# A change to a kernel

A Trainium2 kernel in raw Bass. Each change is traced through the code before it is run; then its result is given, and at the end why.

## The inputs

From the reference program:

~~~python
kernel_name = 'mk_seq_preln_d4_jaxref_r8_15c01c'
~~~

The reference program's inputs, by name, type and shape:

~~~text
L0_attn_x: float32 [8, 512, 128]
L0_attn_norm_w: float32 [128]
L0_attn_in_proj_w: float32 [512, 128]
L0_attn_out_proj_w: float32 [128, 256]
L0_attn_conv_w_f: float32 [256, 1, 4]
L0_attn_conv_b_f: float32 [256]
L0_attn_xproj_w_f: float32 [40, 256]
L0_attn_dtproj_w_f: float32 [256, 8]
L0_attn_dtproj_b_f: float32 [256]
L0_attn_A_log_f: float32 [256, 16]
L0_attn_D_f: float32 [256]
L0_attn_conv_w_b: float32 [256, 1, 4]
L0_attn_conv_b_b: float32 [256]
L0_attn_xproj_w_b: float32 [40, 256]
L0_attn_dtproj_w_b: float32 [256, 8]
L0_attn_dtproj_b_b: float32 [256]
L0_attn_A_log_b: float32 [256, 16]
L0_attn_D_b: float32 [256]
L0_ffn_gate_w: float32 [16, 128]
L0_ffn_gate_b: float32 [16]
L0_ffn_We1: float32 [16, 128, 64]
L0_ffn_be1: float32 [16, 64]
L0_ffn_We2: float32 [16, 64, 128]
L0_ffn_be2: float32 [16, 128]
L0_ffn_We3: float32 [16, 128, 64]
L0_ffn_be3: float32 [16, 64]
L0_ffn_ws1: float32 [128, 128]
L0_ffn_bs1: float32 [128]
L0_ffn_ws2: float32 [128, 128]
L0_ffn_bs2: float32 [128]
L0_ffn_ws3: float32 [128, 128]
L0_ffn_bs3: float32 [128]
L1_attn_Wq: float32 [128, 1024]
L1_attn_Wk: float32 [128, 1024]
L1_attn_Wv: float32 [128, 1024]
L1_attn_Wo: float32 [1024, 128]
L1_attn_rel_bias_table: float32 [32, 16]
L1_ffn_W: float32 [128, 128]
L1_ffn_b: float32 [128]
L1_ffn_R: float32 [8, 128]
L1_ffn_A: float32 [8, 16, 128]
L1_ffn_B: float32 [8, 128, 16]
L2_attn_W_qkv: float32 [384, 128]
L2_attn_W_o: float32 [128, 128]
L2_ffn_Wq: float32 [128, 128]
L2_ffn_bq: float32 [128]
L2_ffn_Wk: float32 [128, 128]
L2_ffn_bk: float32 [128]
L2_ffn_Wv: float32 [128, 128]
L2_ffn_bv: float32 [128]
L2_ffn_Wo: float32 [128, 128]
L2_ffn_bo: float32 [128]
L2_ffn_Wg: float32 [128, 8]
L2_ffn_bg: float32 [8]
L2_ffn_W1: float32 [8, 128, 512]
L2_ffn_b1: float32 [8, 512]
L2_ffn_W2: float32 [8, 512, 128]
L2_ffn_b2: float32 [8, 128]
L2_ffn_g1: float32 [128]
L2_ffn_be1: float32 [128]
L2_ffn_g2: float32 [128]
L2_ffn_be2: float32 [128]
L3_attn_W_qkv: float32 [384, 128]
L3_attn_W_o: float32 [128, 128]
L3_attn_W_LTM: float32 [16, 8, 8]
L3_attn_V_gs: float32 [16]
L3_attn_V_T0: float32 [16]
L3_attn_beta_tau: float32 [16]
L3_attn_beta_gm: float32 [16]
L3_attn_C_ch: float32 [16]
L3_attn_gamma: float32 [16]
L3_attn_alpha_ppd: float32 [1]
L3_attn_IC_threshold: float32 [1]
L3_ffn_Wg: float32 [8, 128]
L3_ffn_W1: float32 [8, 256, 128]
L3_ffn_b1: float32 [8, 256]
L3_ffn_A1: float32 [8, 16, 128]
L3_ffn_B1: float32 [8, 256, 16]
L3_ffn_W2: float32 [8, 128, 256]
L3_ffn_b2: float32 [8, 128]
L3_ffn_A2: float32 [8, 16, 256]
L3_ffn_B2: float32 [8, 128, 16]
L3_ffn_W3: float32 [8, 256, 128]
L3_ffn_b3: float32 [8, 256]
L3_ffn_A3: float32 [8, 16, 128]
L3_ffn_B3: float32 [8, 256, 16]
~~~

## The kernel

This version passes the check below. Parts that the changes do not touch are left out, as marked.

~~~python
from contextlib import ExitStack
import numpy as np
import concourse.bass as bass
from concourse import mybir
ALU = mybir.AluOpType
ACT = mybir.ActivationFunctionType
F32 = mybir.dt.float32
BF16 = mybir.dt.bfloat16
AX = mybir.AxisListType
P = 128
D = 128
SEQ = 512
NJ = SEQ // P
# ... lines 14 to 21 left out
H = 16
DK = 64
TW = SEQ + P * (NJ - 1)
HD = 8
HS = 64
SPLITS = 6
SK = SPLITS * HD
SM = SK + 3
# ... lines 30 to 35 left out
NG = H * HD * HD // P
class Chain:
    def __init__(self, eng, sem):
        self.eng, self.sem, self.n = eng, sem, 0
    def __call__(self, ins):
        self.n += 1
        ins.then_inc(self.sem, 1)
        self.eng.wait_ge(self.sem, self.n)
class Pieces:
    pass
def bass_mk_seq(nc, x, cols_f, cols_b, wf, wb, lora, lora_cols, onehot, table, out):
# ... lines 47 to 63 left out
    BANKS = top.enter_context(nc.psum_tensor("BANKS", [P, 8, 512], F32))
    PS = [BANKS[:, i, :] for i in range(8)]
    ident = W("ident")
    ident_b = WBF("ident_b")
    bias_dram = nc.dram_tensor("bias_line", [H, 1024], F32, kind="Internal").ap()
    tiles = "p (j d) -> p j d"
    class Stage:
# ... lines 71 to 74 left out
        def sb(self, name, shape, dt=F32, scope=None):
            return sbt(scope or self.ctx, f"{self.name}_{name}", shape, dt)
        def sem(self, name):
            s = self.ctx.enter_context(nc.semaphore(f"{self.name}_{name}"))
            self.sems[name] = s
            return s
# ... lines 81 to 92 left out
    def norm_tiles(st, tag, src, dst, dst_t, rms=False, gain_t=None, gain=None, shift=None, extra=None,
                   transposed=True):
        ch, normed = st.sem(f"{tag}_chain"), st.sem(f"{tag}_normed")
        turned, evac = st.sem(f"{tag}_turned"), st.sem(f"{tag}_evac")
        shifted, rooted = st.sem(f"{tag}_shifted"), st.sem(f"{tag}_rooted")
        sq = XT if rms else None
        with nc.Block() as block:
# ... lines 100 to 104 left out
            def _(dve):
                link = Chain(dve, ch)
# ... lines 107 to 121 left out
                for j in range(NJ):
# ... lines 123 to 127 left out
                    if gain is not None:
# ... lines 129 to 132 left out
                if extra is not None:
                    dve.wait_ge(normed, NJ)
                    extra(link)
            if transposed:
                @block.tensor
                def _(pe):
                    for j in range(NJ):
                        pe.wait_ge(normed, j + 1)
                        nc.tensor.transpose(PS[7][:, j * P:(j + 1) * P], dst[:, j, :], ident).then_inc(turned, 1)
                @block.scalar
                def _(act):
                    act.wait_ge(turned, NJ)
                    if gain_t is not None:
                        nc.scalar.activation(dst_t[:, :], PS[7][:, :], ACT.Copy, scale=gain_t).then_inc(evac, 1)
                    else:
                        nc.scalar.copy(dst_t[:, :], PS[7][:, :]).then_inc(evac, 1)
# ... lines 149 to 161 left out
    def gates(st, src_t, w_gate, E, comb, comb_t, bias=None, grouped_bias=None, eps=None):
# ... lines 163 to 166 left out
        ch, logits, shifted = st.sem("gchain"), st.sem("logits"), st.sem("shifted")
        exped, combed, turned, moved = st.sem("exped"), st.sem("combed"), st.sem("gturned"), st.sem("gmoved")
# ... lines 169 to 172 left out
        def turn(pe):
            pe.wait_ge(combed, 1)
            for j in range(NJ):
                last = nc.tensor.transpose(PS[7][0:E, j * P:(j + 1) * P], comb[:, j, :], ident)
            last.then_inc(turned, 1)
# ... lines 178 to 180 left out
        def move(act):
            act.wait_ge(turned, 1)
            nc.scalar.copy(comb_t[0:E, :], PS[7][0:E, :]).then_inc(moved, 1)
        def weights(dve, beside=lambda i: None):
            link = Chain(dve, ch)
# ... lines 186 to 188 left out
            if bias is not None:
                link(V.tensor_tensor(lg[:, :, :], raw, bc(bias.unsqueeze(1), [P, NJ, E]), ALU.add))
# ... lines 191 to 195 left out
            link(V.tensor_reduce(m1[:, :], ex[:, :, :], AX.X, ALU.add))
            link(V.reciprocal(m1[:, :], m1[:, :]))
            link(V.tensor_tensor(ex[:, :, :], ex[:, :, :], bc(m1[:, :].unsqueeze(2), [P, NJ, E]), ALU.mult))
            beside(0)
            score = ex
            if grouped_bias is not None:
                link(V.tensor_tensor(lg[:, :, :], ex[:, :, :], bc(grouped_bias.unsqueeze(1), [P, NJ, E]), ALU.add))
                q = lg[:, :, :].rearrange("p j (g k) -> p j g k", k=4)
                t = [t4[:, i, :, :] for i in range(6)]
                V.tensor_tensor(t[0], q[:, :, :, 0], q[:, :, :, 1], ALU.max)
                V.tensor_tensor(t[1], q[:, :, :, 0], q[:, :, :, 1], ALU.min)
                V.tensor_tensor(t[2], q[:, :, :, 2], q[:, :, :, 3], ALU.max)
                link(V.tensor_tensor(t[3], q[:, :, :, 2], q[:, :, :, 3], ALU.min))
                V.tensor_tensor(t[4], t[0], t[2], ALU.max)
                V.tensor_tensor(t[5], t[0], t[2], ALU.min)
                link(V.tensor_tensor(t[1], t[1], t[3], ALU.max))
                link(V.tensor_tensor(t[5], t[5], t[1], ALU.max))
                link(V.tensor_tensor(t[4], t[4], t[5], ALU.add))
                top2_mask(link, t[4], t[0], 4, big1, big2, rank[:, :, 0:4])
                link(V.tensor_scalar(t[1], t[0], 1.0, BIG, ALU.subtract, ALU.mult))
                link(V.tensor_tensor(q, q, bc(t[1].unsqueeze(3), [P, NJ, 4, 4]), ALU.add))
                score = lg
            beside(1)
            top2_mask(link, score[:, :, :], mask[:, :, :], E, big1, big2, rank[:, :, :])
            if eps is None:
                V.tensor_tensor(comb[:, :, :], ex[:, :, :], mask[:, :, :], ALU.mult).then_inc(combed, 1)
            else:
                link(V.tensor_tensor(ex[:, :, :], ex[:, :, :], mask[:, :, :], ALU.mult))
                link(V.tensor_reduce(m1[:, :], ex[:, :, :], AX.X, ALU.add))
                if eps:
                    link(V.tensor_scalar(m1[:, :], m1[:, :], eps, None, ALU.add))
                link(V.reciprocal(m1[:, :], m1[:, :]))
                V.tensor_tensor(comb[:, :, :], ex[:, :, :], bc(m1[:, :].unsqueeze(2), [P, NJ, E]),
                                ALU.mult).then_inc(combed, 1)
            beside(2)
        pieces = Pieces()
# ... lines 232 to 252 stand in the diff
            order += [("S", s)] * (s < N) + [("T", s - LAG)] * (0 <= s - LAG)
        slot = {item: n % RING for n, item in enumerate(order)}
        def bank_free(pe, item):
            n = order.index(item)
            if n >= RING:
                kind, i = order[n - RING]
                pe.wait_ge(maxed if kind == "S" else exped, i + 1)
        def span(kind, i):
            tile = i % PER // 2
            if not causal:
                return 0, SEQ
            return (0, P * (tile + 1)) if kind == "S" else (P * tile, SEQ)
        def banks(kind, i):
            lo, hi = span(kind, i)
            k = 2 * slot[kind, i]
            return BANKS[:, k:k + 2, lo:hi]
        with nc.Block() as block:
            @block.tensor
            def _(pe):
                def score(kind, i, left, right, later, sem):
                    bank_free(pe, (kind, i))
                    tile = i % PER // 2
                    lo, hi = span(kind, i)
                    out = banks(kind, i)
                    for h in range(2):
                        a = left[HS * h:HS * (h + 1), P * tile:P * (tile + 1)]
                        last = nc.tensor.matmul(out[:, h, :], a, right[HS * h:HS * (h + 1), lo:hi],
                                                start=True, stop=not causal)
                    if causal:
                        for h in range(2):
# ... lines 283 to 295 stand in the diff
                            pe.wait_ge(o_normed, g - 1)
                        view = parts_q[:, :, :].rearrange("p (j r) s -> p j (r s)", j=NJ)
                        bank = PS[7].bitcast(BF16)
                        for pair in range(2):
                            for j in range(NJ):
                                last = nc.tensor.transpose(bank[:, (pair * NJ + j) * P:(pair * NJ + j + 1) * P],
                                                           view[:, j, (2 * g + pair) * P:(2 * g + pair + 1) * P], ident_b)
                        last.then_inc(q_turned, 1)
                    i = s - LAG
                    if 0 <= i < N:
                        g = i // PER
                        if i % PER == 0:
                            pe.wait_ge(q_moved, g + 1)
                        r = 2 * g + i % 2
                        score("T", i, turned[1][:, r, :], qm[:, g % 2, i % 2, :], WBF("later_T"), t_done)
                    i = s - LAG - 2
                    if 0 <= i < N and i % 2:
                        g, kt = i // PER, i % PER // 2
                        pe.wait_ge(exped, i + 1)
                        if kt == 0 and g:
                            pe.wait_ge(o_moved, g)
                        lo = P * kt if causal else 0
                        for h in range(GH):
                            last = nc.tensor.matmul(PS[6][VW * h:VW * (h + 1), lo:], vals[:, kt, GH * g + h, :],
                                                    prob[:, (i - 1 + h // 2) % PR, h % 2, lo:],
                                                    start=(kt == 0), stop=(kt == NJ - 1))
                        last.then_inc(weighed, 1)
                    i = s - LAG - 4
                    if 0 <= i < N and i % PER == PER - 1:
                        g = i // PER
                        pe.wait_ge(o_moved, g + 1)
                        pe.wait_ge(q_moved, min(g + 2, NGR))
                        if g == NGR - 1:
                            pe.wait_ge(o_normed, g)
                        for j in range(NJ):
                            last = nc.tensor.transpose(PS[7][:, j * P:(j + 1) * P], ot[:, g % 2, j * P:(j + 1) * P], ident)
# ... lines 332 to 337 stand in the diff
                        act.wait_ge(q_turned, g + 1)
                        nc.scalar.copy(qm[:, g % 2, :, :].rearrange("p a t -> p (a t)"), PS[7].bitcast(BF16)).then_inc(q_moved, 1)
                    i = s - LAG - 3
                    if 0 <= i < N and i % PER == PER - 1:
                        g = i // PER
                        act.wait_ge(weighed, NJ * (g + 1))
                        if g >= 2:
                            act.wait_ge(o_turned, g - 1)
                        nc.scalar.copy(ot[:, g % 2, :], PS[6]).then_inc(o_moved, 1)
                    i = s - LAG
                    if 0 <= i < N:
                        act.wait_ge(t_done, i + 1)
                        if i >= PR:
                            act.wait_ge(weighed, (i - PR) // 2 + 1)
                        lo, hi = span("T", i)
                        nc.scalar.activation(prob[:, i % PR, :, lo:hi], banks("T", i), ACT.Exp).then_inc(exped, 1)
            @block.vector
            def _(dve):
                V = nc.vector
                link = Chain(dve, ch)
                part = parts_q[:, :, :].rearrange("p (j h) s -> p j h s", j=NJ)
                for s in range(N + LAG + 7):
                    if s < N:
                        g, j = s // PER, s % PER // 2
                        h = GH * g + 2 * (s % 2)
                        dve.wait_ge(s_done, s + 1)
                        V.tensor_reduce(nmax[:, j, h:h + 2], banks("S", s), AX.X, ALU.max, negate=True).then_inc(maxed, 1)
                        if s % PER == PER - 1:
                            dve.wait_ge(maxed, s + 1)
                            m = nmax[:, :, GH * g:GH * (g + 1)]
                            for lvl in range(3):
                                p = part[:, :, GH * g:GH * (g + 1), SK + lvl]
                                ins = V.tensor_copy(p, m)
                                if lvl < 2:
                                    link(ins)
# ... lines 373 to 375 left out
                    if 0 <= i < N and i % PER == PER - 1:
                        g = i // PER
                        dve.wait_ge(o_turned, g + 1)
                        got = PS[7].rearrange("p (j h v) -> p j h v", j=NJ, v=VW)
                        link(V.reciprocal(rden[:, :, :], got[:, :, :, HD]))
                        out = O[:, :, GH * g * HD:GH * (g + 1) * HD].rearrange("p j (h v) -> p j h v", v=HD)
                        V.tensor_tensor(out, got[:, :, :, 0:HD], bc(rden[:, :, :].unsqueeze(3), [P, NJ, GH, HD]),
                                        ALU.mult).then_inc(o_normed, 1)
        held.close()
    with Stage("init") as st:
        ld, ld_b, ld_x, ch = st.sem("ld"), st.sem("ld_b"), st.sem("ld_x"), st.sem("ch")
        fold, folded = st.sem("fold"), st.sem("folded")
        ach, line, lined, stored = st.sem("ach"), st.sem("line"), st.sem("lined"), st.sem("stored")
        LO = st.sb("LO", [R1, lora.shape[1]])
        OH = st.sb("OH", [32, 1024])
        TB = st.sb("TB", [32, H])
        LN = st.sb("LN", [H, 1024])
# ... lines 393 to 395 left out
        with nc.Block() as block:
# ... lines 397 to 422 left out
            def _(pe):
                pe.wait_ge(ld_x, 48)
                for i in range(2):
                    nc.tensor.matmul(PS[6 + i][0:H, :], TB[:, :], OH[:, i * 512:(i + 1) * 512],
                                     start=True, stop=True).then_inc(line, 1)
                for i, (a, b, w) in enumerate(jobs()):
# ... lines 429 to 432 left out
            def _(dve):
                link = Chain(dve, ch)
                V = nc.vector
                for i in range(2):
                    dve.wait_ge(line, i + 1)
                    V.tensor_copy(LN[:, i * 512:(i + 1) * 512], PS[6 + i][0:H, :]).then_inc(lined, 1)
                dve.wait_ge(ld, 128)
                for i, (a, b, w) in enumerate(jobs()):
# ... lines 441 to 448 left out
        T = {n: st.sb(f"m_{n}", [P, NG]) for n in ("v", "a", "e", "l", "sp", "g", "t", "c", "u")}
        dv, da = st.sem("dv"), st.sem("da")
        with nc.Block() as block:
            @block.vector
            def _(dve):
                V = nc.vector
                n = [0]
                def link(ins):
                    ins.then_inc(dv, 1)
                    n[0] += 1
                    dve.wait_ge(dv, n[0])
                t = {k: v[:, :] for k, v in T.items()}
# ... lines 461 to 481 left out
            def _(act):
                t = {k: v[:, :] for k, v in T.items()}
# ... lines 484 to 486 left out
                nc.scalar.activation(t["l"], t["e"], ACT.Ln, bias=1.0).then_inc(da, 1)
# ... lines 488 to 495 left out
    with nc.Fori(0, x.shape[0]) as b:
        with Stage("mamba") as st:
            got = st.sem("got")
# ... lines 499 to 514 left out
            XR = st.sb("XR", [P, NJ, D], scope=short)
            norm_tiles(st, "inner", XN, XR, XT, rms=True, gain_t=W("norm_w"), extra=keep_residual)
            xi = st.sb("xi", [P, 2, ND, SEQ + PAD], scope=short)
            rem = st.sb("rem", [96, SEQ], scope=short)
            soft = st.sb("soft", [P, 2, ND, SEQ], scope=short)
            pr, zr, conv, conved = st.sem("projected"), st.sem("padded"), st.sem("conv"), st.sem("conved")
            zed, xid, rch, silu = st.sem("zed"), st.sem("xid"), st.sem("reversed"), st.sem("silu")
            xpd, xpb, sc, dtd, dpr = (st.sem(n) for n in ("xp_dt", "xp_bc", "bc_chain", "dt_moved", "delta_ps"))
            ab, ex, ln_, wch, dd = (st.sem(n) for n in ("abs", "exp", "ln", "soft_chain", "delta_done"))
            with nc.Block() as block:
# ... lines 525 to 549 left out
                def _(act):
                    def dt_rows(d):
                        act.wait_ge(xpd, d + 1)
                        nc.scalar.copy(dts[0:DTR, d, :], PS[2 + d][0:DTR, :]).then_inc(dtd, 1)
                    for t in range(ND):
                        act.wait_ge(pr, t + 1)
                        nc.scalar.copy(xi[:, 0, t, PAD:], PS[t][:, :]).then_inc(xid, 1)
# ... lines 557 to 572 left out
                    for d in range(2):
                        act.wait_ge(ex, d + 1)
                        nc.scalar.activation(soft[:, d, :, :], du[:, d, :, :], ACT.Ln, bias=1.0).then_inc(ln_, 1)
# ... lines 576 to 631 left out
            b_cast, c_cast, c_cp, dec, drv = st.sem("b_cast"), st.sem("c_cast"), st.sem("c_cp"), st.sem("dec"), st.sem("drv")
            scn, rd, acc, yev = st.sem("scn"), st.sem("rd"), st.sem("acc"), st.sem("yev")
            dud = st.sem("du_done")
            ych, outp, cleared = st.sem("ych"), st.sem("outp"), st.sem("cleared")
            with nc.Block() as block:
# ... lines 637 to 665 left out
                def _(act):
                    for m in range(STEPS):
# ... lines 668 to 678 left out
                        nc.scalar.copy(c_all[:, m % 2, :], PS[2 + m % 2][:, :]).then_inc(c_cp, 1)
# ... lines 680 to 702 left out
                        V.scalar_tensor_tensor(ysum[:, t, :], xc[:, 0, t, :], W("D")[:, t:t + 1], PS[4 + t][:, :],
                                               ALU.mult, ALU.add)
                        link(V.scalar_tensor_tensor(xc[:, 1, t, :], xc[:, 1, t, :], W("D")[:, ND + t:ND + t + 1],
                                                    PS[6 + t][:, :], ALU.mult, ALU.add))
# ... lines 707 to 720 left out
        with Stage("moe0") as st:
# ... lines 722 to 725 left out
            cp3, cp3_t, left = st.sb("cp3", [P, NJ, 96], BF16), st.sb("cp3_t", [96, SEQ], BF16), st.sb("left", [P, NJ, E0])
            s1, s3 = st.sb("s1", [P, 2, SEQ]), st.sb("s3", [P, 2, SEQ])
            g = st.sb("g", [P, NP0 + 1, SEQ])
            zeroed, pch, parted, parts_turned, parts_moved = (
                st.sem(n) for n in ("zeroed", "pch", "parted", "parts_turned", "parts_moved"))
            hid, acted, multiplied, picked, weighed, down, ch = (
                st.sem(n) for n in ("hid", "acted", "multiplied", "picked", "weighed", "down", "ch"))
            order = [NP0] + list(range(NP0))
            with nc.Block() as block:
                @block.tensor
                def _(pe):
# ... lines 737 to 743 left out
                    for i, r in enumerate(order):
# ... lines 745 to 752 left out
                    for j in range(NJ):
                        last = nc.tensor.transpose(PS[7].bitcast(BF16)[0:96, j * P:(j + 1) * P], cp3[:, j, :], ident_b)
                    last.then_inc(parts_turned, 1)
                    pe.wait_ge(parts_moved, 1)
                    gate.turn(pe)
                    for r in range(NP0 + 2):
                        if r < NP0:
                            if r >= 2:
                                pe.wait_ge(weighed, r - 1)
                            nc.tensor.matmul(PS[4 + r % 2], WBF("pick_e", 96)[:, r * P:(r + 1) * P], cp3_t[:, :],
                                             start=True, stop=True).then_inc(picked, 1)
                        if r >= 2:
                            pe.wait_ge(weighed, r - 1)
# ... lines 766 to 772 left out
                def _(act):
                    gate.exponents(act)
                    for i, r in enumerate(order):
# ... lines 776 to 778 left out
                        nc.scalar.activation(s1[:, i % 2, :], PS[i % 2], ACT.Silu, bias=W("be1")[:, r:r + 1])
                        nc.scalar.activation(s3[:, i % 2, :], PS[2 + i % 2], ACT.Identity,
                                             bias=W("be3")[:, r:r + 1]).then_inc(acted, 1)
                    act.wait_ge(parts_turned, 1)
                    nc.scalar.copy(cp3_t[:, :], PS[7].bitcast(BF16)[0:96, 0:SEQ]).then_inc(parts_moved, 1)
                    gate.move(act)
                @block.gpsimd
                def _(pool):
                    nc.gpsimd.memset(cp3[:, :, :], 0.0).then_inc(zeroed, 1)
                    for i, r in enumerate(order):
# ... lines 789 to 791 left out
                def _(dve):
# ... lines 793 to 798 left out
                    for lvl in range(3):
                        part = cp3[:, :, 32 * lvl:32 * lvl + E0]
                        ins = V.tensor_copy(part, src)
                        if lvl < 2:
                            link(ins)
                            link(V.tensor_tensor(left[:, :, :], src, part, ALU.subtract))
                            src = left[:, :, :]
                    ins.then_inc(parted, 1)
                    link = Chain(dve, ch)
                    link(V.tensor_tensor(X[:, :, :], X[:, :, :], bc(W("bs2").unsqueeze(1), [P, NJ, D]), ALU.add))
                    for r in range(NP0):
                        dve.wait_ge(multiplied, r + 2)
                        dve.wait_ge(picked, r + 1)
                        V.tensor_tensor(g[:, r, :], g[:, r, :], PS[4 + r % 2], ALU.mult).then_inc(weighed, 1)
                    dve.wait_ge(down, NP0 + 2)
                    V.tensor_tensor(X[:, :, :], X[:, :, :], PS[6].rearrange(tiles, j=NJ), ALU.add)
        with Stage("attn1") as st:
            norm_tiles(st, "ln", X, XN, XT)
            PAIR = 2 * NJ
            U, NPAIR = H * NJ, H // 2
# ... lines 819 to 821 left out
            qk = st.sb("qk", [P, 2, 2, SEQ])
            vals = st.sb("vals", [P, 2, NJ, 2 * DK])
# ... lines 824 to 829 left out
            toep_ld = [st.sem(f"toep_ld{i}") for i in range(4)]
            made, moved, scored, maxed, exped, inverted, scaled = (
                st.sem(n) for n in ("made", "moved", "scored", "maxed", "exped", "inverted", "scaled"))
            turned, evac, weighed, emptied, projected = (
                st.sem(n) for n in ("turned", "evac", "weighed", "emptied", "projected"))
# ... lines 835 to 841 left out
            with nc.Block() as block:
                @block.sync
                def _(sp):
                    for h in range(H):
# ... lines 846 to 851 left out
                def _(pe):
# ... lines 853 to 865 left out
                    for s in range(U + PROJECT):
                        if s < U:
# ... lines 868 to 873 left out
                            q, k = qk[o:o + DK, r % 2, 0, :], qk[o:o + DK, r % 2, 1, :]
                            nc.tensor.matmul(PS[s % NS_], q[:, j * P:(j + 1) * P], k, start=True, stop=True).then_inc(scored, 1)
                        u = s - TURN
                        if 0 <= u < U:
# ... lines 878 to 883 left out
                            last.then_inc(turned, 1)
                        u = s - WEIGH
                        if 0 <= u < U and u % 2:
# ... lines 887 to 891 left out
                            for kt in range(NJ):
                                for a in range(2):
                                    last = nc.tensor.matmul(PS[5][DK * a:DK * (a + 1), j * P:(j + 1) * P],
                                                            vals[:, r % 2, kt, DK * a:DK * (a + 1)],
                                                            probt[:, (u - 1 + a) % NT_, kt * P:(kt + 1) * P],
                                                            start=(kt == 0), stop=(kt == NJ - 1), skip_group_check=True)
                            last.then_inc(weighed, 1)
# ... lines 899 to 910 left out
                def _(act):
                    def move(r, i):
                        act.wait_ge(made, 3 * r + i + 1)
                        bank = made_bank(r, i)
                        if i == 2:
                            if r >= 2:
                                act.wait_ge(weighed, NJ * (r - 1))
                            nc.scalar.copy(vals[:, r % 2, :, :], bank.rearrange("p (j v) -> p j v", j=NJ)).then_inc(moved, 1)
                        else:
                            dst = qk[:, r % 2, i, :].rearrange("p (j t) -> p j t", j=NJ)
                            nc.scalar.copy(dst if i else dst[:, :, ::-1],
                                           bank.rearrange("p (j t) -> p j t", j=NJ)).then_inc(moved, 1)
                    for i in range(3):
                        move(0, i)
                    for s in range(U + PROJECT):
                        if s < U:
                            act.wait_ge(maxed, s + 1)
                            if s >= NP_:
                                act.wait_ge(turned, s - NP_ + 1)
                            nc.scalar.activation(prob[:, s % NP_, :], biased[:, s % NS_, :], ACT.Exp, bias=nmax[:, s:s + 1],
                                                 scale=-1.0, accum_out=den[:, s:s + 1]).then_inc(exped, 1)
                        u = s - TURN
                        if 0 <= u < U:
                            act.wait_ge(turned, u + 1)
                            if u >= NT_:
                                act.wait_ge(weighed, (u - NT_) // 2 + 1)
                            nc.scalar.copy(probt[:, u % NT_, :], PS[3 + u % 2]).then_inc(evac, 1)
                        u = s - EMPTY + 1
                        if 0 <= u < U and u % PAIR == PAIR - 1:
                            r = u // PAIR
                            act.wait_ge(weighed, NJ * (r + 1))
                            if r >= 2:
                                act.wait_ge(projected, r - 1)
                            nc.scalar.copy(ot[:, r % 2, :].rearrange("p (j t) -> p j t", j=NJ)[:, :, ::-1],
# ... lines 945 to 971 left out
        with Stage("lora1") as st:
# ... lines 973 to 976 left out
            low, gated, tn, ev, dn, ch = (st.sem(n) for n in ("low", "gated", "tn", "ev", "dn", "ch"))
            with nc.Block() as block:
                @block.tensor
                def _(pe):
# ... lines 981 to 983 left out
                                                start=True, stop=True)
                    last.then_inc(low, 1)
                    for j in range(NJ):
                        nc.tensor.matmul(PS[2][:, j * P:(j + 1) * P], XT[:, j * P:(j + 1) * P], W("W_T"),
                                         start=(j == 0), stop=False, skip_group_check=True)
                    pe.wait_ge(gated, 1)
                    for j in range(NJ):
                        last = nc.tensor.transpose(PS[1][:, j * P:(j + 1) * P], gh[:, j, :], ident)
                    last.then_inc(tn, 1)
                    pe.wait_ge(ev, 1)
                    for j in range(NJ):
                        last = nc.tensor.matmul(PS[2][:, j * P:(j + 1) * P], gh_t[:, j * P:(j + 1) * P], W("B1"),
                                                start=False, stop=(j == NJ - 1), skip_group_check=True)
                    last.then_inc(dn, 1)
                @block.vector
                def _(dve):
                    gate.weights(dve)
                    link = Chain(dve, ch)
                    dve.wait_ge(gate.combed, 1)
                    dve.wait_ge(low, 1)
                    for j in range(NJ):
                        last = nc.vector.tensor_tensor(
                            gh[:, j, :].rearrange("p (e r) -> p e r", r=R1),
                            PS[0][:, j * P:(j + 1) * P].rearrange("p (e r) -> p e r", r=R1),
                            bc(comb[:, j, :].unsqueeze(2), [P, E1, R1]), ALU.mult)
                    last.then_inc(gated, 1)
                    link(nc.vector.tensor_tensor(X[:, :, :], X[:, :, :], bc(W("b_1").unsqueeze(1), [P, NJ, D]), ALU.add))
                    dve.wait_ge(dn, 1)
                    nc.vector.tensor_tensor(X[:, :, :], X[:, :, :], PS[2][:, :].rearrange(tiles, j=NJ), ALU.add)
                @block.scalar
                def _(act):
                    gate.exponents(act)
                    act.wait_ge(tn, 1)
                    nc.scalar.copy(gh_t[:, :], PS[1][:, :]).then_inc(ev, 1)
        def rope_attention(st, w_qkv, bias, half, causal, O):
# ... lines 1019 to 1071 stand in the diff
                    link = Chain(dve, ch)
                    if bias is None:
# ... lines 1074 to 1082 stand in the diff
                        if half:
                            v = t[:, :, :].rearrange("p j (h a f) -> p j h a f", a=2, f=HD // 2)
                            return v[:, :, :, 0, :], v[:, :, :, 1, :]
                        v = t[:, :, :].rearrange("p j (h f a) -> p j h f a", a=2, f=HD // 2)
                        return v[:, :, :, :, 0], v[:, :, :, :, 1]
                    x1, x2 = ends(qkv)
                    r1, r2 = ends(rot)
                    shape = [P, NJ, 2 * H, HD // 2]
                    f = "p (j f) -> p j f"
                    cos = bc(W("cos").rearrange(f, j=NJ).unsqueeze(2), shape)
                    sin = bc(W("sin").rearrange(f, j=NJ).unsqueeze(2), shape)
                    t1, t2 = (tmp[:, i, :, :].rearrange("p j (h f) -> p j h f", f=HD // 2) for i in range(2))
                    V.tensor_tensor(t1, x1, cos, ALU.mult)
                    link(V.tensor_tensor(t2, x2, sin, ALU.mult))
                    link(V.tensor_tensor(r1, t1, t2, ALU.subtract))
                    V.tensor_tensor(t1, x1, sin, ALU.mult)
# ... lines 1099 to 1119 stand in the diff
            ot = st.sb(f"{tag}_ot", [P, SEQ])
            with nc.Block() as block:
                @block.tensor
                def _(pe):
                    for j in range(NJ):
                        last = nc.tensor.transpose(PS[0][:, j * P:(j + 1) * P], O[:, j, :], ident)
                    last.then_inc(tn, 1)
                    pe.wait_ge(ev, 1)
                    for j in range(NJ):
                        last = nc.tensor.matmul(PS[1][:, j * P:(j + 1) * P], ot[:, j * P:(j + 1) * P], w_o,
                                                start=True, stop=True)
                    last.then_inc(dn, 1)
                @block.scalar
                def _(act):
                    act.wait_ge(tn, 1)
                    nc.scalar.copy(ot[:, :], PS[0][:, :]).then_inc(ev, 1)
                @block.vector
                def _(dve):
                    link = Chain(dve, ch)
                    if bias is not None:
                        link(nc.vector.tensor_tensor(add_to[:, :, :], add_to[:, :, :], bc(bias.unsqueeze(1), [P, NJ, D]), ALU.add))
                    dve.wait_ge(dn, 1)
                    nc.vector.tensor_tensor(add_to[:, :, :], add_to[:, :, :], PS[1][:, :].rearrange(tiles, j=NJ), ALU.add)
        with Stage("attn2") as st:
            norm_tiles(st, "ln", X, XN, XT)
            O = st.sb("O", [P, NJ, D])
            rope_attention(st, W("qkv2"), None, False, True, O)
            project_back(st, "pb", O, W("o2"), X)
        def experts(st, gate, w_up, w_gate, b_up, b_gate, w_down, b_down, E, tiles_per, func, comb, comb_t, acc):
            n = E * tiles_per
            NB = 2 if w_gate is not None else 4
            a1 = st.sb("a1", [P, 3, SEQ])
            s1 = st.sb("s1", [P, 2, SEQ]) if w_gate is not None else None
            hid, acted, gated, used, weighed, ch = (st.sem(f"x_{k}") for k in ("hid", "acted", "gated", "used", "weighed", "ch"))
            hidden_done = gated if w_gate is not None else acted
            with nc.Block() as block:
                @block.tensor
                def _(pe):
                    def down(i):
                        e, t = i // tiles_per, i % tiles_per
                        pe.wait_ge(hidden_done, i + 1)
                        if t == 0 and e >= 2:
                            pe.wait_ge(weighed, e - 1)
# ... lines 1163 to 1168 left out
                    for i in range(n):
# ... lines 1170 to 1172 left out
                        if w_gate is not None:
# ... lines 1174 to 1178 left out
                        if i == n // 2:
                            gate.turn(pe)
# ... lines 1181 to 1186 left out
                def _(act):
                    gate.exponents(act)
                    for i in range(n):
# ... lines 1190 to 1192 left out
                        if w_gate is None:
                            if i >= 3:
                                act.wait_ge(used, i - 2)
                            nc.scalar.activation(a1[:, i % 3, :], PS[i % NB][:, :], func, bias=b_up[:, i:i + 1]).then_inc(acted, 1)
                        else:
                            if i >= 2:
                                act.wait_ge(gated, i - 1)
                            nc.scalar.activation(s1[:, i % 2, :], PS[i % NB][:, :], func, bias=b_up[:, i:i + 1]).then_inc(acted, 1)
                @block.vector
                def _(dve):
                    V = nc.vector
                    link = Chain(dve, ch)
                    def weigh(e):
# ... lines 1206 to 1209 left out
                        last.then_inc(weighed, 1)
                        dve.wait_ge(weighed, e + 1)
                    def multiply(i):
                        if w_gate is not None:
# ... lines 1214 to 1227 left out
        with Stage("block2") as st0:
            Y = st0.sb("Y", [P, NJ, D])
            with Stage("inner2") as st:
                norm_tiles(st, "ln", X, XN, XT)
                O = st.sb("O", [P, NJ, D])
                rope_attention(st, W("qkv3"), W("bqkv3"), True, False, O)
                project_back(st, "pb", O, W("o3"), XN, bias=W("bo3"))
            norm_tiles(st0, "ln1", XN, Y, XT, gain=W("g1"), shift=W("be1_2"))
            comb, comb_t = st0.sb("comb", [P, NJ, E2]), st0.sb("comb_t", [E2, SEQ])
            gate = gates(st0, XT, W("Wg2"), E2, comb, comb_t, bias=W("bg2"), eps=0.0)
# ... lines 1238 to 1241 left out
        with Stage("memory") as st:
            norm_tiles(st, "ln", X, XN, XT)
            qkv = st.sb("qkv", [P, NJ, 3 * D])
            sq = st.sb("sq", [P, NJ, D])
            mu = st.sb("mu", [P, NJ * H])
            var = st.sb("var", [P, NJ * H])
            root = st.sb("root", [P, NJ * H])
            qkv_t = st.sb("qkv_t", [P, 3, SEQ])
            pj, cp, ch, kn, tn, ev, vsh, vrt = (st.sem(n) for n in ("pj", "cp", "ch", "kn", "tn", "ev", "vsh", "vrt"))
            with nc.Block() as block:
                @block.tensor
                def _(pe):
                    for j in range(NJ):
                        nc.tensor.matmul(PS[j][:, 0:3 * D], XT[:, j * P:(j + 1) * P], W("qkv4"),
                                         start=True, stop=True).then_inc(pj, 1)
                    for n, i in enumerate((0, 2, 1)):
# ... lines 1258 to 1261 left out
                        for j in range(NJ):
                            last = nc.tensor.transpose(PS[4 + n][:, j * P:(j + 1) * P], qkv[:, j, i * D:(i + 1) * D], ident)
                        last.then_inc(tn, 1)
                @block.scalar
                def _(act):
                    for j in range(NJ):
                        act.wait_ge(pj, j + 1)
                        nc.scalar.copy(qkv[:, j, :], PS[j][:, 0:3 * D]).then_inc(cp, 1)
                    act.wait_ge(vsh, 1)
                    nc.scalar.activation(root[:, :], var[:, :], ACT.Sqrt).then_inc(vrt, 1)
                    for n, i in enumerate((0, 2, 1)):
                        act.wait_ge(tn, n + 1)
                        nc.scalar.copy(qkv_t[:, i, :], PS[4 + n][:, :]).then_inc(ev, 1)
                @block.vector
                def _(dve):
                    link = Chain(dve, ch)
                    V = nc.vector
                    dve.wait_ge(cp, NJ)
                    k = qkv[:, :, D:2 * D].rearrange("p j (h f) -> p j h f", f=HD)
                    s4 = sq[:, :, :].rearrange("p j (h f) -> p j h f", f=HD)
                    shape = [P, NJ, H, HD]
# ... lines 1283 to 1285 left out
                    link(V.tensor_scalar(mu[:, :], mu[:, :], 1.0 / HD, None, ALU.mult))
# ... lines 1287 to 1289 left out
                    V.tensor_scalar(var[:, :], var[:, :], 1.0 / HD, EPS, ALU.mult, ALU.add).then_inc(vsh, 1)
# ... lines 1291 to 1302 left out
            reps, vd, hd, sd, gd, summed, yev, dn = (st.sem(n) for n in ("reps", "vd", "hd", "sd", "gd", "summed", "yev", "dn"))
            with nc.Block() as block:
                @block.tensor
                def _(pe):
                    def total(g):
                        pe.wait_ge(gd, g + 1)
                        nc.tensor.matmul(PS[6][:, :], W("sum_e")[:, P - 2 * HD * (g + 1):2 * P - 2 * HD * (g + 1)], red[:, g % 2, :],
# ... lines 1310 to 1327 left out
                def _(act):
# ... lines 1329 to 1335 left out
                    nc.scalar.copy(yt[:, :], PS[6][:, :]).then_inc(yev, 1)
# ... lines 1337 to 1353 left out
        with Stage("moe3") as st:
# ... lines 1355 to 1359 left out
            written = st.sem("written")
# ... lines 1361 to 1366 left out
def constants():
# ... lines 1368 to 1371 left out
    inv = (1.0 / (np.float32(10000.0) ** (np.arange(0, HD, 2, dtype=np.float32) / np.float32(HD)))).astype(np.float32)
    ang = (np.arange(SEQ, dtype=np.float32)[:, None] * inv[None]).astype(np.float32)
    for n, f in (("cos", np.cos), ("sin", np.sin)):
        c[n] = f(ang.astype(np.float64)).reshape(NJ, P, HD // 2).transpose(1, 0, 2).reshape(P, -1)
    pairs = P // HD
    c["sum_e"] = np.pad(np.repeat(np.eye(pairs), HD, axis=0), ((0, 0), (P - pairs, P - pairs)))
    b = {**tri, "ident_b": np.eye(P), "later": np.triu(np.full((P, P), -1e30), 1),
# ... lines 1379 to 1382 left out
    c["rows_d"] = np.repeat(eye, HD, axis=1)
    c["rows_e"] = np.tile(eye.reshape(P, H, 1, HD), (1, 1, HD, 1)).reshape(P, -1)
    return c, b
def relative_buckets():
# ... lines 1387 to 1391 left out
    out = out + np.where(rp < 8, rp, np.minimum(large, nb - 1))
    return (np.arange(32)[:, None] == out[None]).astype(np.float32)
def kernel(**inputs):
# ... lines 1395 to 1400 left out
    def pack(items, index, rows, dtype=np.float32):
        at, parts = 0, []
        for name, a in items:
# ... lines 1404 to 1409 left out
            parts.append(full)
        return np.ascontiguousarray(np.concatenate(parts, 1))
    def rows(v):
        return np.broadcast_to(v.reshape(1, -1), (P, v.size))
    def feat(v):
        return v.reshape(-1, P).T
# ... lines 1416 to 1420 left out
    items += [
        ("norm_w", g[a + "norm_w"][:, None]), ("in_T", g[a + "in_proj_w"].T), ("out_T", down(g[a + "out_proj_w"].T)),
        ("conv_w", np.stack([g[a + "conv_w" + s].reshape(ND, P, KC) for s in both]).transpose(2, 0, 1, 3)),
        ("conv_b", np.stack([g[a + "conv_b" + s].reshape(ND, P) for s in both]).transpose(2, 0, 1)),
        ("xp_bc", np.stack([np.tile(g[a + "xproj_w" + s][DTR:].T.reshape(ND, P, 2 * NS), (1, 1, 3)) for s in both]).transpose(2, 0, 1, 3)),
        ("xp_dt", np.stack([g[a + "xproj_w" + s][:DTR].T.reshape(ND, P, DTR) for s in both]).transpose(2, 0, 1, 3)),
        ("dt_T", np.concatenate([np.concatenate([g[a + "dtproj_w" + s].T, g[a + "dtproj_b" + s][None]], 0) for s in both], 1)),
        ("A", np.stack([g[a + "A_log" + s].reshape(ND, P, NS) for s in both]).transpose(2, 0, 1, 3)),
        ("D", np.stack([g[a + "D" + s].reshape(ND, P) for s in both]).transpose(2, 0, 1)),
        ("gate_T", g[f + "gate_w"].T), ("gate_b", rows(g[f + "gate_b"])),
# ... lines 1431 to 1437 left out
        ("W_T", g[l + "W"].T), ("R_T", g[l + "R"].T), ("A1_T", g[l + "A"].reshape(-1, D).T),
        ("B1", g[l + "B"].transpose(0, 2, 1).reshape(-1, D)), ("b_1", rows(g[l + "b"])),
        ("qkv2", g[m + "W_qkv"].T), ("o2", g[m + "W_o"].T),
# ... lines 1441 to 1446 left out
        ("qkv4", g[t + "W_qkv"].T), ("o4", g[t + "W_o"].T), ("LTM", feat(g[t + "W_LTM"].ravel())),
        ("Wg3", g[k + "Wg"].T), ("W1_3", g[k + "W1"].transpose(2, 0, 1)), ("W3_3", g[k + "W3"].transpose(2, 0, 1)),
# ... lines 1449 to 1451 left out
    for name, key in (("Vgs", "V_gs"), ("VT0", "V_T0"), ("btau", "beta_tau"), ("bgm", "beta_gm"), ("Cch", "C_ch"), ("gam", "gamma")):
        items.append((name, feat(np.repeat(g[t + key], HD * HD))))
# ... lines 1454 to 1468 left out
~~~

## The check

Each version is built for the chip and then run in the instruction-level simulator with its race detector on. The run must end, and the outputs must be finite and agree with the reference within bounds. A version can fail by a data race, a semaphore race, a deadlock, NaN or inf, wrong values, a read of memory that it has not written, or a refusal by the build. The simulator fills memory that was never written with NaN and refuses most reads of bytes that still belong to an earlier tile.

## Change 1, to the kernel above

~~~diff
--- before.py
+++ after.py
@@ -232,21 +232,24 @@
         pieces.products, pieces.turn, pieces.exponents, pieces.move, pieces.weights = products, turn, exponents, move, weights
         pieces.combed, pieces.moved = combed, moved
         return pieces
-    def head8_attention(st, parts_q, turned, vals, causal, O):
+    def head8_attention(st, parts, vals, causal, O):
         NGR = H // GH
         PER = 2 * NJ
         LAG = PER + 2
         RING = 3
         PR = 4
         held = ExitStack()
+        parts_q = parts[0]
+        NTURN = H
+        turned = [st.sb(f"parts_{n}T", [P, H // 2, SEQ], BF16, scope=held) for n in "qk"]
         qm = st.sb("qm", [P, 2, 2, SEQ], BF16, scope=held)
         prob = st.sb("prob", [P, PR, 2, SEQ], scope=held)
         nmax = st.sb("nmax", [P, NJ, H], scope=held)
         ot = st.sb("o_t", [P, 2, SEQ], scope=held)
         rden = st.sb("rden", [P, NJ, GH], scope=held)
         s_done, t_done, maxed, exped, split = (st.sem(n) for n in ("s_done", "t_done", "maxed", "exped8", "split"))
-        q_turned, q_moved, weighed, o_moved, o_turned, o_normed, ch = (
-            st.sem(n) for n in ("q_turned", "q_moved", "weighed", "o_moved", "o_turned", "o_normed", "chain8"))
+        q_turned, q_moved, weighed, o_moved, o_turned, o_normed, ch, tn, ev = (st.sem(n) for n in (
+            "q_turned", "q_moved", "weighed", "o_moved", "o_turned", "o_normed", "chain8", "parts_turned", "parts_moved"))
         N = NGR * PER
         order = []
         for s in range(N + LAG):
@@ -283,13 +286,31 @@
                             o = P * tile - lo
                             last = nc.tensor.matmul(out[:, h, o:o + P], ident_b, later, start=False, stop=True)
                     last.then_inc(sem, 1)
+                def turn(n):
+                    r, i = n // 2, (1, 0)[n % 2]
+                    if n >= 2:
+                        pe.wait_ge(ev, n - 1)
+                    view = parts[i][:, :, :].rearrange("p (j r) s -> p j (r s)", j=NJ)
+                    for j in range(NJ):
+                        last = nc.tensor.transpose(PS[6 + n % 2].bitcast(BF16)[:, j * P:(j + 1) * P],
+                                                   view[:, j, r * P:(r + 1) * P], ident_b)
+                    last.then_inc(tn, 1)
+                for n in range(4):
+                    turn(n)
                 for s in range(N + LAG + 6):
                     if s < N:
                         r = 2 * (s // PER) + s % 2
+                        if s % PER < 2:
+                            pe.wait_ge(ev, 2 * (r + 1))
                         score("S", s, turned[0][:, r, :], turned[1][:, r, :], WBF("later"), s_done)
+                        if 4 + 2 * s < NTURN:
+                            turn(4 + 2 * s)
+                            turn(5 + 2 * s)
                     if s % PER == 1 and 1 <= s // PER <= NGR:
                         g = s // PER - 1
                         pe.wait_ge(split, g + 1)
+                        if g == 0:
+                            pe.wait_ge(ev, NTURN)
                         if g == 1:
                             pe.wait_ge(q_moved, 1)
                         if g >= 2:
@@ -332,6 +353,10 @@
                         last.then_inc(o_turned, 1)
             @block.scalar
             def _(act):
+                for n in range(NTURN):
+                    act.wait_ge(tn, n + 1)
+                    nc.scalar.copy(turned[(1, 0)[n % 2]][:, n // 2, :],
+                                   PS[6 + n % 2][:, 0:SEQ // 2].bitcast(BF16)).then_inc(ev, 1)
                 for s in range(N + LAG + 6):
                     if s % PER == 1 and 1 <= s // PER <= NGR:
                         g = s // PER - 1
@@ -1019,53 +1044,45 @@
             held = ExitStack()
             vals = st.sb("vals", [P, NJ, H, VW], scope=held)
             parts = [st.sb(f"parts_{n}", [P, NJ * H, HS], BF16, scope=held) for n in "qk"]
-            turned = [st.sb(f"parts_{n}T", [P, H // 2, SEQ], BF16, scope=held) for n in "qk"]
             short = ExitStack()
             qkv = st.sb("qkv", [P, NJ, 2 * D], scope=short)
             rot = st.sb("rot", [P, NJ, 2 * D], scope=short)
             tmp = st.sb("tmp", [P, 2, NJ, D], scope=short)
-            pj, vcp, qcp, ch = (st.sem(n) for n in ("pj", "vcp", "qcp", "rchain"))
-            ready, tn, ev, zero = (st.sem(n) for n in ("ready", "ttn", "tev", "zero"))
+            pj, qcp, vcp, ch, split_off = (st.sem(n) for n in ("pj", "qcp", "vcp", "rchain", "split_off"))
+            slots = (((0, 1, 2), (3, 4), (5,)), ((0, 3, 5), (1, 4), (2,)))
+            part = [t[:, :, :].rearrange("p (j h) s -> p j h s", j=NJ) for t in parts]
             with nc.Block() as block:
                 @block.gpsimd
                 def _(pool):
                     nc.gpsimd.memset(vals[:, :, :, HD + 1:], 0.0)
                     nc.gpsimd.memset(vals[:, :, :, HD], 1.0)
-                    nc.gpsimd.memset(parts[0][:, :, SK:], 0.0).then_inc(zero, 1)
-                    nc.gpsimd.memset(parts[1][:, :, SK:SM], 1.0).then_inc(zero, 1)
-                    nc.gpsimd.memset(parts[1][:, :, SM:], 0.0).then_inc(zero, 1)
+                    for j in range(NJ if bias is not None else 0):
+                        pool.wait_ge(vcp, j + 1)
+                        nc.gpsimd.tensor_tensor(vals[:, j, :, 0:HD], vals[:, j, :, 0:HD],
+                                                bias[:, 2 * D:3 * D].rearrange("p (h v) -> p h v", v=HD), ALU.add)
+                    nc.gpsimd.memset(parts[0][:, :, SK:], 0.0)
+                    nc.gpsimd.memset(parts[1][:, :, SK:SM], 1.0)
+                    nc.gpsimd.memset(parts[1][:, :, SM:], 0.0)
                 @block.tensor
                 def _(pe):
                     for j in range(NJ):
                         nc.tensor.matmul(PS[j][:, 0:3 * D], XT[:, j * P:(j + 1) * P], w_qkv,
                                          start=True, stop=True).then_inc(pj, 1)
-                    pe.wait_ge(zero, 3)
-                    n = 0
-                    for i in range(2):
-                        pe.wait_ge(ready, i + 1)
-                        view = parts[i][:, :, :].rearrange("p (j r) s -> p j (r s)", j=NJ)
-                        for r in range(H // 2):
-                            if n >= 4:
-                                pe.wait_ge(ev, n - 3)
-                            bank = PS[4 + n % 4].bitcast(BF16)
-                            for j in range(NJ):
-                                last = nc.tensor.transpose(bank[:, j * P:(j + 1) * P],
-                                                           view[:, j, r * P:(r + 1) * P], ident_b)
-                            last.then_inc(tn, 1)
-                            n += 1
                 @block.scalar
                 def _(act):
-                    for j in range(NJ if bias is None else 0):
+                    for j in range(NJ):
                         act.wait_ge(pj, j + 1)
-                        nc.scalar.copy(qkv[:, j, :], PS[j][:, 0:2 * D]).then_inc(qcp, 1)
+                        if bias is None:
+                            nc.scalar.copy(qkv[:, j, :], PS[j][:, 0:2 * D]).then_inc(qcp, 1)
                         nc.scalar.copy(vals[:, j, :, 0:HD],
                                        PS[j][:, 2 * D:3 * D].rearrange("p (h v) -> p h v", v=HD)).then_inc(vcp, 1)
                     n = 0
                     for i in range(2):
-                        for r in range(H // 2):
-                            act.wait_ge(tn, n + 1)
-                            nc.scalar.copy(turned[i][:, r, :], PS[4 + n % 4][:, 0:SEQ // 2].bitcast(BF16)).then_inc(ev, 1)
+                        for where in slots[i][:2]:
                             n += 1
+                            act.wait_ge(split_off, n)
+                            for w in where[1:]:
+                                nc.scalar.copy(part[i][:, :, :, w * HD:(w + 1) * HD], part[i][:, :, :, where[0] * HD:(where[0] + 1) * HD])
                 @block.vector
                 def _(dve):
                     V = nc.vector
@@ -1074,9 +1091,7 @@
                         dve.wait_ge(qcp, NJ)
                     else:
                         for j in range(NJ):
-                            dve.wait_ge(pj, j + 1)
-                            V.tensor_tensor(vals[:, j, :, 0:HD], PS[j][:, 2 * D:3 * D].rearrange("p (h v) -> p h v", v=HD),
-                                            bias[:, 2 * D:3 * D].rearrange("p (h v) -> p h v", v=HD), ALU.add)
+                            dve.wait_ge(vcp, j + 1)
                             last = V.tensor_tensor(qkv[:, j, :], PS[j][:, 0:2 * D], bias[:, 0:2 * D], ALU.add)
                         link(last)
                     def ends(t):
@@ -1099,21 +1114,20 @@
                     link(V.tensor_tensor(t2, x2, cos, ALU.mult))
                     link(V.tensor_tensor(r2, t1, t2, ALU.add))
                     link(V.tensor_scalar(rot[:, :, 0:D], rot[:, :, 0:D], float(HD) ** -0.5, None, ALU.mult))
-                    for i, slots in enumerate((((0, 1, 2), (3, 4), (5,)), ((0, 3, 5), (1, 4), (2,)))):
-                        left = rot[:, :, i * D:(i + 1) * D]
-                        flat = left.rearrange("p j (h f) -> p j h f", f=HD)
-                        part = parts[i][:, :, :].rearrange("p (j h) s -> p j h s", j=NJ)
-                        for lvl, where in enumerate(slots):
-                            first = part[:, :, :, where[0] * HD:(where[0] + 1) * HD]
+                    n = 0
+                    for i in range(2):
+                        flat = rot[:, :, i * D:(i + 1) * D].rearrange("p j (h f) -> p j h f", f=HD)
+                        for lvl, where in enumerate(slots[i]):
+                            first = part[i][:, :, :, where[0] * HD:(where[0] + 1) * HD]
                             if lvl == 2:
-                                V.tensor_copy(first, flat).then_inc(ready, 1)
+                                V.tensor_copy(first, flat)
                                 continue
-                            link(V.tensor_copy(first, flat))
-                            for w in where[1:]:
-                                V.tensor_copy(part[:, :, :, w * HD:(w + 1) * HD], first)
+                            n += 1
+                            V.tensor_copy(first, flat).then_inc(split_off, 1)
+                            dve.wait_ge(split_off, n)
                             link(V.tensor_tensor(flat, flat, first, ALU.subtract))
             short.close()
-            head8_attention(st, parts[0], turned, vals, causal, O)
+            head8_attention(st, parts, vals, causal, O)
             held.close()
         def project_back(st, tag, O, w_o, add_to, bias=None):
             tn, ev, dn, ch = (st.sem(f"{tag}_{n}") for n in ("tn", "ev", "dn", "ch"))
~~~

### Trace

1. Hunks in order.
- `head8_attention` now takes `parts`. It allocates `turned` (two bf16 [P,8,512]) in its own `held` scope and adds semaphores `tn`, `ev`. `NTURN = H` = 16.
- PE gains `turn(n)`, writing PS[6]/PS[7]. It calls turns 0..3 up front and two more after scores S0 to S5, with `ev` waits before scores and before the first q re-transpose.
- ACT gains 16 copies of PS[6]/PS[7] to `turned`, ahead of its main loop.
- `rope_attention` loses `turned`, `ready`, `tn`, `ev`, `zero` and the PE transposes. It gains `split_off`. `slots` and `part` move out of the DVE body.
- Pool adds the V bias in SBUF after `vcp`. ACT copies V from PSUM in both modes and duplicates split parts. DVE waits `vcp` before its biased adds.

2. Names and unpacking. The head8 tuple has nine targets (`q_turned` to `ev`) and nine strings. The rope tuple has five and five. `parts_q = parts[0]` still feeds the DVE `part` view and PE's re-transpose view. `parts_turned` also names a semaphore in `moe0`, but the name carries the stage prefix. Each name resolves.

3. Space. `turned` costs 2·8·512·2 = 16384 bytes per partition. Formerly it lived through both phases; now it is created after `short.close()` has released `qkv`, `rot`, `tmp` (4096 bytes each). In the head8 phase the same buffers are live as before, and the rope phase is 16 KiB smaller. No peak grows.

4. Rope V path. PE writes PS[0..3] with `pj` increments. ACT waits `pj >= j+1` and copies columns 256:384 to `vals[:, j, :, 0:HD]`, raising `vcp`. Pool waits `vcp >= j+1` and adds `bias` in place. Its operands are `vals` and `bias`, the latter from `W(...)`, as in the DVE add; neither is PSUM, so the ban on GpSimd touching PSUM is respected. Pool's unwaited memsets hit columns HD and HD+1 onward, disjoint from 0:8. ACT on `vals` j+1 and Pool on `vals` j are disjoint too.

5. Can ACT and DVE collide in a PSUM bank with bias? The Trainium skill's PSUM page makes even two reads of one bank × quadrant a collision. For j=0, DVE does `dve.wait_ge(vcp, j + 1)`, so ACT's read of PS[0] is complete; ACT is then on PS[1]. At j=3, DVE reads PS[3] after `vcp` 4. The dropped `pj` wait is implied through ACT's wait. Without bias, DVE only waits `qcp >= 4` and reads no PSUM. The banks never overlap.

6. Split duplication. DVE: `V.tensor_copy(first, flat).then_inc(split_off, 1)`, then `dve.wait_ge(split_off, n)`, n = 1..4 over (i,lvl) = (0,0),(0,1),(1,0),(1,1). ACT walks `slots[i][:2]` in the same order with the same n.
- i=0: slot 0 goes to 1 and 2, slot 3 to 4, and DVE writes 5.
- i=1: slot 0 goes to 3 and 5, slot 1 to 4, and DVE writes 2.
All six slots, columns 0:48, are filled for both. `first` is never rewritten, so a late ACT is harmless. Does DVE's subtraction see the finished `first`? The `split_off` wait replaces the old `link`. The next level's `flat` is guarded by the remaining `link` on the subtraction. One producer feeds `split_off`, and both waits are at-least waits on exact counts.

7. Removed waits: `zero >= 3` and `ready >= 1, 2` once ordered Pool memsets and DVE splits before PE transposes. Now the transposes sit in the next `nc.Block()`. The last Pool memsets, ACT copies and level-2 DVE copies carry no increment, so the end of the block must order them. What the block does at its exit is not printed; the unchanged design hands over in this way at a plain point: `project_back` ends with an unsignalled DVE write of `add_to`, which the next stage's norm reads. The same boundary covers `turned` reusing bytes of `qkv`/`rot`/`tmp`. This is the assumption carrying most weight here.

8. Turn indices. `r, i = n // 2, (1, 0)[n % 2]`: n=0 turns k r=0 into PS[6], n=1 q r=0 into PS[7], n=15 q r=7 into PS[7]. ACT writes `turned[(1, 0)[n % 2]][:, n // 2, :]`, the same mapping. Four transposes fill 512 bf16 = 256 fp32 columns, exactly `PS[..][:, 0:SEQ // 2]`. Each transpose writes 128 unit-step bf16 from a 4-byte boundary, legal and correctly placed for 2-byte transposes.

9. Bank reuse. Turn n waits `ev >= n-1`, the count after copy n-2, the last reader of that bank. n=2 waits 1; n=9 waits 8; n=15 waits 14. Adjacent turns use different banks, so ACT's read of one and PE's write of the other are separate. Closed by `pe.wait_ge(ev, n - 1)`.

10. Scores. s=0: r=0, `ev >= 2`, covering k and q r=0. s=1: r=1, `ev >= 4`. s=8: r=2, `ev >= 6`; s=25: r=7, `ev >= 16`. If NGR is 4, s=25 is the last new r. Later s in the same period repeat r. Extra turns run where `4 + 2 * s < 16`, s=0..5, giving n=4..15: 16 in total, matching ACT's loop.

11. Deadlock through ACT's long prologue? ACT stays there until `tn` 16, issued after S5. PE needs before that: `ev` values that ACT delivers in turn, and from S3 `bank_free`, where the first ten order items are S (LAG = 10). S3 needs `maxed >= 1`, S5 needs `maxed >= 3`, all from DVE, which needs only `s_done`. `exped` is not needed until T items occupy ring slots, after s=10. No cycle.

12. Does DVE's split into `parts_q` columns SK+lvl overtake the turns reading those columns? The first write is at s=7 after `s_done >= 8`. That increment sits on S7's last matmul, issued after turn(15) at s=5. The tensor engine page states matmuls complete in program order, and a transpose is a matmul in transpose mode. So all q turns have read the zeros first, and the initial scores keep the zero correction.

13. PS[7] and PS[6] handover. At s=9, g=0, PE waits `split >= 1` and then `ev >= NTURN` before the eight q transposes into PS[7]. PS[6] is first used by weighting at s=13 (i=1), behind that same wait on PE's queue. T scores from s=10 read `turned[1]` with all 16 copies done. ACT's main loop starts on `q_turned` only after its prologue. The PS[6] matmuls begin with `start=(kt == 0)`, so leftovers from turns do not accumulate.

14. Weighing. The riskiest new access is the first q re-transpose over PS[7], closed by `pe.wait_ge(ev, NTURN)`; next is the cross-block read of `parts`, resting on the block boundary. Parts columns 0:48 and 48:64 are all written. No printed line produces a fault, so the forecast is that the version passes.

Verdict before the run: it passes the check (chance of passing: 90 in 100).

### Result

The version passed the check.

## Why change 1 passed

A near version was refused by the build:

~~~text
ValueError: I-5071 (InstTensorTensor): ins[0], tensor 'BANKS', is in PSUM, which the Pool engine (nc.gpsimd) cannot read or write, and the compiler refuses it. Issue this instruction on nc.vector or nc.scalar, or give it a tensor in SBUF
  line 1479, in kernel: bass_mk_seq(nc, d["in_x"], cols, cols_b, d["in_wf"], d["in_wb"], d["in_lora"], lora_cols, d["in_onehot"], d["in_table"], out)
  line 1246, in bass_mk_seq: rope_attention(st, W("qkv3"), W("bqkv3"), True, False, O)
  line 1055, in rope_attention: @block.gpsimd
  line 1061, in _: nc.gpsimd.tensor_tensor(vals[:, j, :, 0:HD], PS[j][:, 2 * D:3 * D].rearrange("p (h v) -> p h v", v=HD),
~~~

From that version to this one:

~~~diff
--- before.py
+++ after.py
@@ -1049,5 +1049,5 @@
             rot = st.sb("rot", [P, NJ, 2 * D], scope=short)
             tmp = st.sb("tmp", [P, 2, NJ, D], scope=short)
-            pj, qcp, ch, split_off, zero = (st.sem(n) for n in ("pj", "qcp", "rchain", "split_off", "zero"))
+            pj, qcp, vcp, ch, split_off = (st.sem(n) for n in ("pj", "qcp", "vcp", "rchain", "split_off"))
             slots = (((0, 1, 2), (3, 4), (5,)), ((0, 3, 5), (1, 4), (2,)))
             part = [t[:, :, :].rearrange("p (j h) s -> p j h s", j=NJ) for t in parts]
@@ -1058,7 +1058,7 @@
                     nc.gpsimd.memset(vals[:, :, :, HD], 1.0)
                     for j in range(NJ if bias is not None else 0):
-                        pool.wait_ge(pj, j + 1)
-                        nc.gpsimd.tensor_tensor(vals[:, j, :, 0:HD], PS[j][:, 2 * D:3 * D].rearrange("p (h v) -> p h v", v=HD),
-                                                bias[:, 2 * D:3 * D].rearrange("p (h v) -> p h v", v=HD), ALU.add).then_inc(zero, 1)
+                        pool.wait_ge(vcp, j + 1)
+                        nc.gpsimd.tensor_tensor(vals[:, j, :, 0:HD], vals[:, j, :, 0:HD],
+                                                bias[:, 2 * D:3 * D].rearrange("p (h v) -> p h v", v=HD), ALU.add)
                     nc.gpsimd.memset(parts[0][:, :, SK:], 0.0)
                     nc.gpsimd.memset(parts[1][:, :, SK:SM], 1.0)
@@ -1071,9 +1071,10 @@
                 @block.scalar
                 def _(act):
-                    for j in range(NJ if bias is None else 0):
+                    for j in range(NJ):
                         act.wait_ge(pj, j + 1)
-                        nc.scalar.copy(qkv[:, j, :], PS[j][:, 0:2 * D]).then_inc(qcp, 1)
+                        if bias is None:
+                            nc.scalar.copy(qkv[:, j, :], PS[j][:, 0:2 * D]).then_inc(qcp, 1)
                         nc.scalar.copy(vals[:, j, :, 0:HD],
-                                       PS[j][:, 2 * D:3 * D].rearrange("p (h v) -> p h v", v=HD))
+                                       PS[j][:, 2 * D:3 * D].rearrange("p (h v) -> p h v", v=HD)).then_inc(vcp, 1)
                     n = 0
                     for i in range(2):
@@ -1091,5 +1092,5 @@
                     else:
                         for j in range(NJ):
-                            dve.wait_ge(zero, j + 1)
+                            dve.wait_ge(vcp, j + 1)
                             last = V.tensor_tensor(qkv[:, j, :], PS[j][:, 0:2 * D], bias[:, 0:2 * D], ALU.add)
                         link(last)
~~~

The riskiest spot is the V bias on Pool. The Trainium skill's PSUM page says GpSimd cannot access PSUM, and the near version's message enforces this: `ins[0], tensor 'BANKS'` belongs to `nc.gpsimd.tensor_tensor(vals[:, j, :, 0:HD], PS[j][:, 2 * D:3 * D]...`, reached from the call with `W("bqkv3")`, the biased one.

Here ACT copies the V columns of PS[j] into `vals` in both modes with `.then_inc(vcp, 1)`. Pool does `pool.wait_ge(vcp, j + 1)` and adds in place, reading `vals` and `bias` only.

The same semaphore keeps the bank free of a collision. DVE does `dve.wait_ge(vcp, j + 1)` before reading PS[j], so ACT's read of that bank is complete, and ACT's `act.wait_ge(pj, j + 1)` carries the matmul's completion. In the near version DVE waited on `zero`, raised by the Pool add, so that role moved to `vcp`.

The moved transposes also hold in the code. `pe.wait_ge(ev, n - 1)` guards the reuse of PS[6] and PS[7] by each turn. `pe.wait_ge(ev, NTURN)` guards the first q re-transpose over PS[7] against 16 copies. The printed ring uses 2·3 = 6 banks, 0 to 5, and stays clear of both.

The trace in hindsight. The forecast was right. Step 4 decided it, by checking that the Pool add has no PSUM operand; step 5 closed the ACT against DVE bank question with the `vcp` wait. Recounted: 16 turns, `ev` 6 at s=8 and 16 at s=25, `maxed` 1 at S3 and 3 at S5, 16384 bytes for `turned`. Step 7 rested on the exit of `nc.Block()`, which is not printed; the simulator pass settles it for the checker only, and a chip was not run. Step 10 took NGR as 4 conditionally; the eight r values of `H // 2` at two per group agree.

To carry over. When elementwise work on a matmul result moves to Pool, check every operand for PSUM; if another engine first copies it to SBUF, check that the Pool read waits for this copy, and that any other engine's read of the same bank × quadrant is ordered against it, as this copy's semaphore does here.
